# A change to a kernel

A Trainium2 kernel in Tile. Each change is traced through the code before it is run; then its result is given, and at the end why.

## The inputs

From the reference program:

~~~python
kernel_name = 'mk_seq_postln_d1_jaxref_r4_f91004'
_drawn_inputs = setup_inputs
def setup_inputs(seed: int=0):
    np.random.seed(seed)
    _w = jnp.asarray
    def _L0_attn_setup():
        import jax, jax.numpy as jnp
        import numpy as np
        B_SZ, L, D, N, R = (2, 512, 512, 128, 128)
        key = jax.random.key(seed)
        ks = jax.random.split(key, 8)
        s = lambda k, shape: jax.random.normal(k, shape, jnp.float32) * 0.02
        return {'x': jax.random.normal(ks[0], (B_SZ, L, D), jnp.float32), 'norm_w': jnp.ones((D,), jnp.float32), 'select_proj_w': s(ks[1], (D, D)), 'select_proj_b': jnp.zeros((D,), jnp.float32), 'select_gate': jnp.ones((D,), jnp.float32), 'x_proj_w': s(ks[2], (R + 2 * N, D)), 'dt_proj_w': s(ks[3], (D, R)), 'dt_proj_b': jnp.zeros((D,), jnp.float32), 'A_log': s(ks[4], (D, N)), 'D_param': jnp.ones((D,), jnp.float32), 'out_proj_w': s(ks[5], (D, D))}
    _L0_attn_in = _L0_attn_setup()
    def _L0_ffn_setup():
        import jax, jax.numpy as jnp
        import numpy as np
        DIM_IN = 512
        DIM_HIDDEN = 2048
        key = jax.random.key(seed)
        k_x, k_g, k_u, k_d = jax.random.split(key, 4)
        s_in = 1.0 / np.sqrt(DIM_IN)
        s_hid = 1.0 / np.sqrt(DIM_HIDDEN)
        x = jax.random.normal(k_x, (4, 512, DIM_IN), dtype=jnp.float32)
        w_gate = jax.random.uniform(k_g, (DIM_HIDDEN, DIM_IN), jnp.float32, -s_in, s_in)
        w_up = jax.random.uniform(k_u, (DIM_HIDDEN, DIM_IN), jnp.float32, -s_in, s_in)
        w_down = jax.random.uniform(k_d, (DIM_IN, DIM_HIDDEN), jnp.float32, -s_hid, s_hid)
        return {'x': x, 'w_gate': w_gate, 'w_up': w_up, 'w_down': w_down}
    _L0_ffn_in = _L0_ffn_setup()
    _d = {'L0_attn_x': _L0_attn_in['x'], 'L0_attn_norm_w': _L0_attn_in['norm_w'], 'L0_attn_select_proj_w': _L0_attn_in['select_proj_w'], 'L0_attn_select_proj_b': _L0_attn_in['select_proj_b'], 'L0_attn_select_gate': _L0_attn_in['select_gate'], 'L0_attn_x_proj_w': _L0_attn_in['x_proj_w'], 'L0_attn_dt_proj_w': _L0_attn_in['dt_proj_w'], 'L0_attn_dt_proj_b': _L0_attn_in['dt_proj_b'], 'L0_attn_A_log': _L0_attn_in['A_log'], 'L0_attn_D_param': _L0_attn_in['D_param'], 'L0_attn_out_proj_w': _L0_attn_in['out_proj_w'], 'L0_ffn_w_gate': _L0_ffn_in['w_gate'], 'L0_ffn_w_up': _L0_ffn_in['w_up'], 'L0_ffn_w_down': _L0_ffn_in['w_down']}
    _x0 = _d['L0_attn_x']
    _d['L0_attn_x'] = jax.random.normal(jax.random.fold_in(jax.random.key(seed), 1), (2, 1024, 512), dtype=_x0.dtype)
    del _x0
    return _d
def setup_inputs(seed=0):
    import zlib
    import numpy as np
    out = dict(_drawn_inputs(seed))
    spreads = {'L0_attn_norm_w': (1.0, 0.2),
     'L0_attn_select_proj_b': (0.0, 0.8),
     'L0_attn_select_gate': (1.0, 0.6),
     'L0_attn_dt_proj_b': (0.0, 0.8),
     'L0_attn_D_param': (1.0, 0.2)}
    factors = {'L0_attn_dt_proj_w': 8.0, 'L0_attn_A_log': 38.692}
    for name, (base, spread) in spreads.items():
        noise = np.random.default_rng([zlib.crc32(name.encode()), seed]).standard_normal(out[name].shape)
        drawn = base * np.exp(spread * noise) if base else spread * noise
        out[name] = jnp.asarray(drawn.astype(out[name].dtype))
    for name, factor in factors.items():
        out[name] = (out[name] * factor).astype(out[name].dtype)
    return out
~~~

## The kernel

This version passes the check below.

~~~python
from contextlib import ExitStack
import concourse.bass as bass
import concourse.tile as tile
from concourse import mybir
from concourse.bass import ts
from concourse.masks import make_identity
from concourse._compat import with_exitstack
FP = mybir.dt.float32
AF = mybir.ActivationFunctionType
ALU = mybir.AluOpType
PSUM = bass.MemoryType.PSUM
DRAM = bass.MemoryType.DRAM
P = 128
S = 32
TC = 256
ROUNDS = ((), (0, 1, 2), (), (), (3, 4, 5), (), (), (6, 7))
PARTS = (4, 0, 3, 3, 0, 3, 3, 0)
RMS_EPS = 1e-6
LN_EPS = 1e-5
V_NORM, V_SELB, V_GATE, V_DTB = range(4)
@with_exitstack
def kernel_body(
    ctx: ExitStack,
    tc: tile.TileContext,
    x: bass.AP,
    x_q: bass.AP,
    x_t: bass.AP,
    vecs: bass.AP,
    d_q: bass.AP,
    a_log: bass.AP,
    a_log_t: bass.AP,
    sel_t: bass.AP,
    xp_t: bass.AP,
    dtw_t: bass.AP,
    out_q: bass.AP,
    wgu_s: bass.AP,
    wd_s: bass.AP,
    out: bass.AP,
):
    nc = tc.nc
    ctx.enter_context(tc.manual_schedule())
    nc.scalar.preload_act_table_set("natural_log_exp_and_others")
    B, L, D = out.shape
    NTT = B * L // P
    N = a_log.shape[2]
    R = dtw_t.shape[0]
    NF = wgu_s.shape[0]
    NM = D // P
    NH = NF // 2
    NJ = TC // P
    HD = D // 2
    NSB = L // S
    NS = B * NSB
    SPC = TC // S
    NC = B * L // TC
    assert N == P and R == P and NM == 4
    xf = x.flatten_outer_dims().rearrange("(c p) d -> c p d", p=P)
    of = out.flatten_outer_dims().rearrange("(c p) d -> c p d", p=P)
    const = ctx.enter_context(tc.tile_pool(name="const", bufs=1))
    small = ctx.enter_context(tc.tile_pool(name="small", bufs=2))
    dram = ctx.enter_context(tc.tile_pool(name="dram", bufs=1, space=DRAM))
    dt0_d = dram.tile([NS, D], FP, name="dt0_d")
    u_d = dram.tile([B * L, D], FP, name="u_d")
    b_d = dram.tile([B * L, N], FP, name="b_d")
    ident = const.tile([P, P], FP, name="ident")
    make_identity(nc, ident)
    ones = const.tile([P, P], FP, name="ones")
    nc.gpsimd.memset(ones, 1.0)
    eps_r = const.tile([P, 1], FP, name="eps_r")
    nc.gpsimd.memset(eps_r, RMS_EPS)
    eps_l = const.tile([P, 1], FP, name="eps_l")
    nc.gpsimd.memset(eps_l, LN_EPS)
    hot = const.tile([P, S], FP, name="hot")
    nc.gpsimd.tensor_copy(hot, ident[:, 0:S])
    for g in range(1, 4):
        nc.gpsimd.tensor_tensor(hot, hot, ident[:, ts(g, S)], ALU.add)
    pick = const.tile([P, 4], FP, name="pick")
    nc.gpsimd.tensor_copy(pick, hot[:, 0:4])
    for g in range(1, 8):
        nc.gpsimd.tensor_tensor(pick, pick, hot[:, ts(g, 4)], ALU.add)
    main = tc.alloc_tile_pool(name="main", bufs=1)
    vec = main.tile([P, 4, NM], FP, name="vec")
    gate_b = main.tile([P, NM], FP, name="gate_b")
    neg = main.tile([P, 2, NM], FP, name="neg")
    a_t = main.tile([P, NM, N], FP, name="a_t")
    a_n = main.tile([P, D], FP, name="a_n")
    dq = main.tile([P, NM], FP, name="dq")
    out_w = main.tile([P, NM, D], FP, name="out_w")
    sel_w = main.tile([P, NM, D], FP, name="sel_w")
    xp_w = main.tile([P, NM, R + 2 * N], FP, name="xp_w")
    dt_w = main.tile([P, D], FP, name="dt_w")
    a_sb = main.tile([P, 3, 32, S], FP, name="a_sb")
    cz = [main.tile([P, 288], FP, name=f"cz{i}") for i in range(3)]
    pre_pool = tc.alloc_tile_pool(name="pre", bufs=1)
    step_pool = tc.alloc_tile_pool(name="step", bufs=2)
    half_pool = tc.alloc_tile_pool(name="half", bufs=2)
    post_pool = tc.alloc_tile_pool(name="post", bufs=1)
    ffn_pool = tc.alloc_tile_pool(name="ffn", bufs=1)
    ps_y = tc.alloc_tile_pool(name="ps_y", bufs=1, space=PSUM)
    ps_m = tc.alloc_tile_pool(name="ps_m", bufs=1, space=PSUM)
    ps_bu = tc.alloc_tile_pool(name="ps_bu", bufs=2, space=PSUM)
    ps_a = tc.alloc_tile_pool(name="ps_a", bufs=2, space=PSUM)
    x_tr = x_t.rearrange("(k p) t -> p k t", p=P)
    first_xT = pre_pool.tile([P, NM, TC], FP, tag="xT", name="xT_0")
    nc.sync.dma_start(first_xT, x_tr[:, :, 0:TC])
    nc.sync.dma_start(vec, vecs)
    nc.sync.dma_start(sel_w, sel_t.rearrange("(k p) e -> p k e", p=P))
    nc.sync.dma_start(xp_w, xp_t.rearrange("(k p) e -> p k e", p=P))
    nc.sync.dma_start(dt_w, dtw_t)
    nc.sync.dma_start(a_t, a_log)
    nc.sync.dma_start(a_n, a_log_t)
    nc.sync.dma_start(dq, d_q)
    nc.sync.dma_start(out_w, out_q.rearrange("(k p) e -> p k e", p=P))
    nc.gpsimd.memset(a_sb, 0.0)
    for t in cz:
        nc.gpsimd.memset(t, 0.0)
    def col(group, m):
        return vec[:, group, m : m + 1]
    for t in (a_t, a_n):
        nc.scalar.activation(t, t, AF.Exp)
        nc.gpsimd.tensor_scalar_mul(t, t, -1.0)
    nc.gpsimd.tensor_tensor(gate_b, vec[:, V_SELB, :], vec[:, V_GATE, :], ALU.mult)
    nc.gpsimd.tensor_scalar_mul(neg[:, 0, :], vec[:, V_GATE, :], -1.0)
    nc.gpsimd.tensor_scalar_mul(neg[:, 1, :], gate_b, -1.0)
    made = {}
    bank_pool = [ps_m]
    def misc(name):
        return bank_pool[0].tile([P, 512], FP, tag="m", name=name)
    def pre(c):
        if c == 0:
            xT = first_xT
        else:
            xT = pre_pool.tile([P, NM, TC], FP, tag="xT", name=f"xT_{c}")
            nc.sync.dma_start(xT, x_tr[:, :, ts(c, TC)])
        rms = pre_pool.tile([P, TC], FP, tag="rms", name=f"rms_{c}")
        low = pre_pool.tile([P, TC], FP, tag="low", name=f"low_{c}")
        dt = pre_pool.tile([P, NM, TC], FP, tag="dt", name=f"dt_{c}", bufs=2)
        u = pre_pool.tile([P, NM, TC], FP, tag="u", name=f"u_{c}")
        c_sb = pre_pool.tile([P, TC], FP, tag="c_sb", name=f"c_sb_{c}", bufs=2)
        made[c] = dt, c_sb
        xn = xT
        def matmuls(ps, w, m, rhs):
            for k in range(NM):
                nc.tensor.matmul(
                    ps[:, 0:TC], w[:, k, ts(m, P)], rhs[:, k, :],
                    start=(k == 0), stop=(k == NM - 1),
                )
                yield "H" if k + 1 < NM else "E"
        yield "E"
        yield "E"
        yield "E"
        nc.scalar.activation(u, xT, AF.Square)
        yield "P"
        ps = misc(f"ss_{c}")
        for k in range(NM):
            nc.tensor.matmul(
                ps[:, 0:TC], ones, u[:, k, :], start=(k == 0), stop=(k == NM - 1)
            )
            yield "H" if k + 1 < NM else "E"
        nc.scalar.activation(rms, ps[:, 0:TC], AF.Ln, bias=eps_r, scale=1.0 / D)
        nc.scalar.activation(rms, rms, AF.Exp, scale=-0.5)
        yield "E"
        for m in range(NM):
            nc.scalar.activation(xT[:, m, :], xT[:, m, :], AF.Copy, scale=col(V_NORM, m))
        yield "E"
        nc.gpsimd.tensor_tensor(
            xn, xT, rms.unsqueeze(1).to_broadcast([P, NM, TC]), ALU.mult
        )
        yield "E"
        yield "P"
        for m in range(NM):
            ps = misc(f"sel_{c}_{m}")
            yield from matmuls(ps, sel_w, m, xn)
            nc.scalar.activation(
                u[:, m, :], ps[:, 0:TC], AF.Relu,
                bias=neg[:, 1, m : m + 1], scale=neg[:, 0, m : m + 1],
            )
            nc.scalar.activation(
                dt[:, m, :], ps[:, 0:TC], AF.Abs, bias=gate_b[:, m : m + 1], scale=col(V_GATE, m)
            )
            yield "P" if m + 1 < NM else "E"
        yield from softplus(dt, u)
        nc.scalar.activation(dt, dt, AF.Exp, scale=-1.0)
        yield "E"
        nc.gpsimd.tensor_tensor(xn, xn, dt, ALU.mult)
        yield "E"
        yield "P"
        for g, dst in ((0, low), (2, c_sb)):
            ps = misc(f"xp_{c}_{g}")
            yield from matmuls(ps, xp_w, g, xn)
            nc.scalar.copy(dst, ps[:, 0:TC])
            yield "P"
        ps = misc(f"b_{c}")
        for j in range(NJ):
            for k in range(NM):
                nc.tensor.matmul(
                    ps[:, ts(j, N)], xn[:, k, ts(j, P)], xp_w[:, k, R : R + N],
                    start=(k == 0), stop=(k == NM - 1),
                )
            yield "H" if j + 1 < NJ else "E"
        bt = pre_pool.tile([P, NJ, N], FP, tag="bt", name=f"bt_{c}")
        nc.scalar.copy(bt, ps[:, 0:TC].rearrange("p (j n) -> p j n", j=NJ))
        nc.sync.dma_start(b_d[ts(c, TC), :].rearrange("(j p) n -> p j n", p=P), bt)
        yield "P"
        for a in range(0, NM, 2):
            ps = misc(f"z_{c}_{a}")
            for m in (a, a + 1):
                nc.tensor.matmul(
                    ps[:, ts(m - a, TC)], dt_w[:, ts(m, P)], low, start=True, stop=True
                )
                yield "H" if m == a else "E"
            for m in (a, a + 1):
                z = ps[:, ts(m - a, TC)]
                nc.scalar.activation(u[:, m, :], z, AF.Relu, bias=col(V_DTB, m))
                nc.scalar.activation(dt[:, m, :], z, AF.Abs, bias=col(V_DTB, m))
            yield "P" if a == 0 else "E"
        yield from softplus(dt, u)
        nc.gpsimd.tensor_tensor(u, dt, xn, ALU.mult)
        yield "E"
        for j in range(NJ):
            yield "P"
            ps = misc(f"uT_{c}_{j}")
            for m in range(NM):
                nc.tensor.transpose(ps[:, ts(m, P)], u[:, m, ts(j, P)], ident)
                if m == 1:
                    yield "H"
            yield "E"
            t = pre_pool.tile([P, D], FP, tag="row", name=f"uT_{c}_{j}")
            nc.scalar.copy(t, ps)
            nc.sync.dma_start(u_d[c * TC + j * P : c * TC + (j + 1) * P, :], t)
        yield "P"
        ps = misc(f"t0_{c}")
        for m in range(NM):
            nc.tensor.matmul(
                ps[0:SPC, ts(m, P)],
                dt[:, m, :].rearrange("p (s t) -> p s t", t=S)[:, :, 0], ident,
                start=True, stop=True,
            )
        yield "E"
        t = pre_pool.tile([P, D], FP, tag="row", name=f"t0_{c}")
        nc.scalar.copy(t[0:SPC, :], ps[0:SPC, :])
        nc.sync.dma_start(dt0_d[ts(c, SPC), :], t[0:SPC, :])
    def softplus(a, r):
        nc.scalar.activation(a, a, AF.Exp, scale=-1.0)
        yield "E"
        nc.scalar.activation(a, a, AF.Ln, bias=ones[:, 0:1])
        yield "E"
        nc.gpsimd.tensor_tensor(a, a, r, ALU.add)
        yield "E"
    def toks(st):
        return ts(st % SPC, S)
    prepared, carried, dus, ddts, hs, ys = {}, {}, {}, {}, {}, {}
    def load(st):
        ub = step_pool.tile([P, 2, P], FP, tag="ub", name=f"ub_{st}")
        rows = u_d[ts(st, S), :].rearrange("t (m g c) -> g t m c", g=4, c=32)
        for g in range(4):
            nc.sync.dma_start(
                ub[ts(g, S), 0, :].rearrange("t (m c) -> t m c", c=32), rows[g]
            )
            nc.sync.dma_start(ub[ts(g, S), 1, :], b_d[ts(st, S), :])
        prepared[st] = ub
        nc.gpsimd.tensor_copy(
            cz[st % 3][:, 28:284].rearrange("p (b w) -> p b w", w=32)[:, :, 0:4],
            made[st // SPC][1][:, toks(st)].rearrange("p (b t) -> p b t", t=4),
        )
        cd = step_pool.tile([P, D], FP, tag="cd", name=f"cd_{st}")
        nc.sync.dma_start(cd, dt0_d[st : st + 1, :].to_broadcast([P, D]))
        carried[st] = cd
    def carry_a(st):
        cd = carried[st]
        nc.gpsimd.tensor_tensor(cd, a_n, cd, ALU.mult)
        nc.scalar.activation(cd, cd, AF.Exp)
    def carry_h(st, i):
        if st % NSB == 0:
            return
        cd = carried[st].rearrange("p (b i e) -> p b i e", i=2, e=16)[:, :, i, :]
        last = hs[2 * (st - 1) + i][:, :, S - 1].rearrange("p (b e) -> p b e", e=16)
        nc.gpsimd.tensor_tensor(cd, cd, last, ALU.mult)
    def diag(j, part):
        h, a = j // 2, 2 * (j % 2)
        if h >= 2 * NS:
            return
        st, i = divmod(h, 2)
        name, m = divmod(part, 2)
        shape = [P, 2, 16, S]
        if name == 0:
            if m == 0:
                ddts[j] = half_pool.tile(shape, FP, tag="ddt", name=f"ddt_{j}")
            nc.gpsimd.tensor_tensor(
                ddts[j][:, m, :, :],
                made[st // SPC][0][:, a + m, toks(st)].unsqueeze(1).to_broadcast([P, 16, S]),
                hot[:, ts(i, 16)].unsqueeze(2).to_broadcast([P, 16, S]),
                ALU.mult,
            )
        else:
            if m == 0:
                dus[j] = half_pool.tile(shape, FP, tag="du", name=f"du_{j}")
            uv = prepared[st][:, 0, :].rearrange("p (m i e) -> p m i e", i=2, e=16)[:, :, i, :]
            nc.gpsimd.tensor_tensor(
                dus[j][:, m, :, :],
                uv[:, a + m, :].unsqueeze(2).to_broadcast([P, 16, S]),
                hot.unsqueeze(1).to_broadcast([P, 16, S]),
                ALU.mult,
            )
    NG = NS * 16
    def place(k):
        h, r = divmod(k, 8)
        m, pair = divmod(r, 2)
        return h, m, pair
    def decay_mm(k, b):
        h, m, pair = place(k)
        g = 2 * pair + b
        ps = ps_a.tile([P, 16, S], FP, tag="a", name=f"a_{k}_{b}")
        nc.tensor.matmul(
            ps, a_t[ts(g, 32), m, :], ddts[k // 4][ts(g, 32), m % 2, :, :],
            start=True, stop=True,
        )
        return ps
    def decay_exp(k, b, ps):
        nc.scalar.activation(
            a_sb[:, k % 3, ts(b, 16), 1:], ps[:, :, 1:], AF.Exp
        )
    def y_round(h, b):
        st, i = divmod(h, 2)
        if i == 0 and b == 0:
            ys[st] = ps_y.tile([P, 512], FP, tag="y", name=f"y_{st}")
        at = 28 + 28 * b
        for m in range(NM):
            nc.tensor.matmul(
                ys[st][ts(m, 32), ts(i, 256)], cz[st % 3][:, at : at + 32],
                hs[h][:, ts(m, 64), ts(b, 4)],
                start=(i == 0 and b == 0), stop=(i == 1 and b == 7),
                skip_group_check=True,
            )
    def y_out(st):
        tt, s = divmod(st, 4)
        if s == 0:
            yrs[tt] = post_pool.tile([P, 4, P], FP, tag="yr", name=f"yr_{tt}")
        yc = post_pool.tile([P, P, 4], FP, tag="yc", name=f"yc_{st}")
        nc.scalar.copy(yc, ys.pop(st).rearrange("p (q t) -> p q t", t=4))
        nc.gpsimd.tensor_tensor(yc, yc, pick.unsqueeze(1).to_broadcast([P, P, 4]), ALU.mult)
        nc.gpsimd.tensor_tensor(yc[:, :, 0:2], yc[:, :, 0:2], yc[:, :, 2:4], ALU.add)
        nc.gpsimd.tensor_tensor(yrs[tt][:, s, :], yc[:, :, 0], yc[:, :, 1], ALU.add)
        if s == 3:
            work.add(post(tt), front=True)
    yrs = {}
    def post(tt):
        zT = post_pool.tile([P, NM, P], FP, tag="zT", name=f"zT_{tt}")
        nc.sync.dma_start(zT, x_q.rearrange("(m p) t -> p m t", p=P)[:, :, ts(tt, P)])
        yield "E"
        yield "E"
        nc.gpsimd.tensor_tensor(zT, zT, dq.unsqueeze(2).to_broadcast([P, NM, P]), ALU.mult)
        yield "E"
        yield "P"
        ps = misc(f"zT_{tt}")
        for s in range(4):
            nc.tensor.transpose(ps[:, ts(s, P)], yrs[tt][:, s, :], ident)
            if s == 1:
                yield "H"
        yield "E"
        z = zT.rearrange("p m (s t) -> p s m t", t=S)
        nc.vector.tensor_tensor(
            z, z, ps.rearrange("p (s m t) -> p s m t", m=NM, t=S), ALU.add
        )
        x1 = post_pool.tile([P, D], FP, tag="x1", name=f"x1_{tt}", bufs=4)
        nc.sync.dma_start(x1, xf[tt])
        yield "P"
        ps = misc(f"op_{tt}")
        for half in (slice(0, 256), slice(256, 512)):
            for k in range(NM):
                nc.tensor.matmul(
                    ps[:, half], zT[:, k, :], out_w[:, k, half], start=(k == 0), stop=(k == NM - 1)
                )
                yield "H" if half.start == 0 or k + 1 < NM else "E"
        nc.vector.tensor_tensor(x1, x1, ps, ALU.add)
        yield "E"
        yield from normalize(x1, f"a{tt}")
        x1s.append(x1)
        if tt % NJ == NJ - 1:
            work.add(ffn(tt // NJ))
    def normalize(t, name):
        mv = stats_of(t, name)
        yield "E"
        rstd = deviation_of(mv, name)
        yield "E"
        nc.gpsimd.tensor_scalar(t, t, mv[:, 0:1], rstd, ALU.subtract, ALU.mult)
    x1s = []
    def ffn(c):
        rows = x1s[NJ * c : NJ * c + NJ]
        pieces = []
        def fetch(n):
            while len(pieces) < min(n, 2 * (NH + 4)):
                part, i = divmod(len(pieces), NH + 4)
                t = ffn_pool.tile([P, 2 * D], FP, tag="w", name=f"w_{c}_{part}_{i}", bufs=4)
                if i < NH:
                    nc.sync.dma_start(t, wgu_s[part * NH + i])
                else:
                    nc.sync.dma_start(t, wd_s[part, i - NH])
                pieces.append(t)
        fetch(2)
        x1T = ffn_pool.tile([P, NM, TC], FP, tag="x1T", name=f"x1T_{c}")
        for j in range(NJ):
            yield "P"
            ps = misc(f"x1T_{c}_{j}")
            for m in range(NM):
                nc.tensor.transpose(ps[:, ts(m, P)], rows[j][:, ts(m, P)], ident)
                if m == 1:
                    yield "H"
            yield "E"
            nc.scalar.copy(x1T[:, :, ts(j, P)], ps.rearrange("p (m t) -> p m t", t=P))
        for part in range(2):
            hid = ffn_pool.tile([P, NH, TC], FP, tag="hid", name=f"hid_{c}_{part}")
            ready = []
            for f in range(NH):
                at = part * (NH + 4) + f
                fetch(at + 3)
                w = pieces[at].rearrange("p (a k h) -> p a k h", a=2, k=NM)
                yield "P"
                ps = misc(f"gu_{c}_{part}_{f}")
                for a in range(2):
                    for k in range(NM):
                        nc.tensor.matmul(
                            ps[:, ts(a, TC)], w[:, a, k, :], x1T[:, k, :],
                            start=(k == 0), stop=(k == NM - 1),
                        )
                        yield "E" if a and k + 1 == NM else "H"
                gu = ffn_pool.tile([P, 2, TC], FP, tag="gu", name=f"gu_{c}_{part}_{f}", bufs=2)
                nc.scalar.copy(gu, ps.rearrange("p (a t) -> p a t", a=2))
                work.add(silu(gu, hid[:, f, :], f"{c}_{part}_{f}", ready), front=True)
            while len(ready) < NH:
                yield "E"
            for half in range(2):
                at = part * (NH + 4) + NH + 2 * half
                fetch(at + 2)
                for j in range(NJ):
                    yield "P"
                    ps = misc(f"d_{c}_{part}_{half}_{j}")
                    for f in range(NH):
                        w = pieces[at + f // 4].rearrange("p (f d) -> p f d", f=4)
                        nc.tensor.matmul(
                            ps[:, 0:HD], hid[:, f, ts(j, P)], w[:, f % 4, :],
                            start=(f == 0), stop=(f == NH - 1),
                        )
                        yield "H" if f + 1 < NH else "E"
                    row = rows[j][:, ts(half, HD)]
                    nc.vector.tensor_tensor(row, row, ps[:, 0:HD], ALU.add)
                    if part and half:
                        work.add(last(NJ * c + j, rows[j]))
                fetch(at + 4)
    def silu(gu, dst, name, ready):
        e = ffn_pool.tile([P, TC], FP, tag="e", name=f"e_{name}", bufs=2)
        g = gu[:, 0, :]
        nc.gpsimd.tensor_scalar_max(g, g, -80.0)
        nc.gpsimd.tensor_tensor(gu[:, 1, :], g, gu[:, 1, :], ALU.mult)
        yield "E"
        nc.scalar.activation(e, g, AF.Exp, scale=-1.0)
        nc.scalar.activation(e, e, AF.Ln, bias=ones[:, 0:1])
        nc.scalar.activation(e, e, AF.Exp, scale=-1.0)
        nc.gpsimd.tensor_tensor(dst, gu[:, 1, :], e, ALU.mult)
        ready.append(dst)
    def last(tt, row):
        yield "E"
        yield from normalize(row, f"f{tt}")
        nc.sync.dma_start(of[tt], row)
    def stats_of(t, name):
        stats = small.tile([P, 6], FP, tag="stats", name=f"stats_{name}")
        mv = small.tile([P, 2], FP, tag="mv", name=f"mv_{name}")
        nc.vector.bn_stats(stats, t)
        nc.vector.bn_aggr(mv, stats)
        return mv
    def deviation_of(mv, name):
        rstd = small.tile([P, 1], FP, tag="rstd", name=f"rstd_{name}")
        nc.scalar.activation(rstd, mv[:, 1:2], AF.Ln, bias=eps_l)
        nc.scalar.activation(rstd, rstd, AF.Exp, scale=-0.5)
        return rstd
    class Work:
        def __init__(self):
            self.gens, self.holder = [], None
        def add(self, gen, front=False):
            item = [gen, next(gen)]
            self.gens.insert(0, item) if front else self.gens.append(item)
            return item
        def step(self, item):
            kind = next(item[0], None)
            if kind is None:
                self.gens.remove(item)
            item[1] = kind
        def others(self):
            for item in list(self.gens):
                if item[1] == "E":
                    if self.holder is item:
                        self.holder = None
                    self.step(item)
        def tensor(self):
            if self.holder is not None:
                if self.holder[1] != "H":
                    return False
                self.step(self.holder)
                return True
            for item in self.gens:
                if item[1] == "P":
                    self.holder = item
                    self.step(item)
                    return True
            return False
        def finish(self, item):
            while item in self.gens:
                self.others()
                self.tensor()
    work = Work()
    def run(gen):
        for _ in gen:
            pass
    run(pre(0))
    load(0)
    carry_a(0)
    for part in range(4):
        diag(0, part)
    diag(1, 0)
    for b in range(2):
        decay_exp(0, b, decay_mm(0, b))
    pres, credit = {}, 0
    for k in range(NG):
        h, m, pair = place(k)
        st, i = divmod(h, 2)
        r = k % 8
        work.others()
        if r == 0:
            hs[h] = half_pool.tile([P, 256, S], FP, tag="h", name=f"h_{h}")
            if i == 1 and st:
                y_out(st - 1)
            if i == 0:
                if st % SPC == 0 and st // SPC + 1 < NC:
                    pres[st // SPC + 1] = work.add(pre(st // SPC + 1), front=True)
                if st + 1 < NS:
                    if (st + 1) % SPC == 0:
                        work.finish(pres[(st + 1) // SPC])
                    load(st + 1)
        bu = ps_bu.tile([P, 32, S], FP, tag="bu", name=f"bu_{k}")
        nxt = []
        for b in range(2):
            g = 2 * pair + b
            nc.tensor.matmul(
                bu[:, ts(b, 16), :], prepared[st][ts(g, 32), 1, :],
                dus[k // 4][ts(g, 32), m % 2, :, :],
                start=True, stop=True,
            )
            if k + 1 < NG:
                nxt.append(decay_mm(k + 1, b))
        if nxt:
            decay_exp(k + 1, 0, nxt[0])
        if st % NSB:
            left = carried[st].rearrange("p (b i e) -> p b i e", i=2, e=16)
            first = bu[:, :, 0].rearrange("p (b e) -> p b e", e=16)
            at = 4 * m + 2 * pair
            nc.vector.tensor_tensor(first, first, left[:, at : at + 2, i, :], ALU.add)
        if nxt:
            decay_exp(k + 1, 1, nxt[1])
        nc.vector.tensor_tensor_scan(
            hs[h][:, ts(r, 32), :].rearrange("p q t -> p (q t)"),
            a_sb[:, k % 3, :, :].rearrange("p q t -> p (q t)"),
            bu.rearrange("p q t -> p (q t)"),
            0.0, ALU.mult, ALU.add,
        )
        if h:
            for b in ROUNDS[r]:
                y_round(h - 1, b)
        credit = min(credit + PARTS[r], 6)
        while PARTS[r] and credit > 0 and work.tensor():
            credit -= 1
        j, r4 = divmod(k, 4)
        if r4 == 3:
            diag(j + 2, 0)
        else:
            diag(j + 1, r4 + 1)
        if r == 1:
            if i == 0 and st:
                carry_h(st, 1)
            if i == 1 and st + 1 < NS:
                carry_h(st + 1, 0)
        if r == 5 and i == 0 and st + 1 < NS:
            carry_a(st + 1)
    for j in range(8):
        y_round(2 * NS - 1, j)
    y_out(NS - 1)
    ps_a.release()
    ps_bu.release()
    bank_pool[0] = tc.alloc_tile_pool(name="ps_m2", bufs=6, space=PSUM)
    while work.gens:
        work.others()
        work.tensor()
    for pool in (
        bank_pool[0], ps_m, ps_y, ffn_pool, post_pool, half_pool, step_pool, pre_pool, main
    ):
        pool.release()
def _laid_out(i):
    import numpy as np
    a = {k: np.asarray(v) for k, v in i.items()}
    d, n = a["L0_attn_A_log"].shape
    x = a["L0_attn_x"]
    def columns(v):
        return v.reshape(d // P, P).T
    q = np.arange(d).reshape(d // P, 4, 2, 16).transpose(0, 2, 1, 3).reshape(-1)
    gu = np.stack([a["L0_ffn_w_gate"], a["L0_ffn_w_up"]])
    gu = gu.reshape(2, -1, P, d // P, P).transpose(1, 4, 0, 3, 2).reshape(-1, P, 2 * d)
    wd = a["L0_ffn_w_down"].T.reshape(2, 2, 4, P, 2, d // 2)
    wd = wd.transpose(0, 4, 1, 3, 2, 5).reshape(2, 4, P, 2 * d)
    vecs = np.stack(
        [
            columns(a["L0_attn_norm_w"]),
            columns(a["L0_attn_select_proj_b"]),
            columns(a["L0_attn_select_gate"]),
            columns(a["L0_attn_dt_proj_b"]),
        ],
        axis=1,
    )
    return {
        "x": x,
        "x_q": x.reshape(-1, d).T[q],
        "x_t": x.reshape(-1, d).T,
        "vecs": vecs,
        "d_q": columns(a["L0_attn_D_param"][q]),
        "a_log": a["L0_attn_A_log"].reshape(d // P, P, n).transpose(1, 0, 2),
        "a_log_t": a["L0_attn_A_log"].T,
        "sel_t": a["L0_attn_select_proj_w"].T,
        "xp_t": a["L0_attn_x_proj_w"].T,
        "dtw_t": a["L0_attn_dt_proj_w"].T,
        "out_q": a["L0_attn_out_proj_w"].T[q],
        "wgu_s": gu,
        "wd_s": wd,
    }
def kernel(**inputs):
    import numpy as _np
    import concourse.bacc as _bacc
    import concourse.tile as _tile
    from concourse import mybir as _mybir
    from concourse.bass_utils import run_bass_kernel_spmd as _run
    nc = _bacc.Bacc("TRN2", target_bir_lowering=False, num_devices=1)
    arrays, args = {}, []
    for name, a in _laid_out(inputs).items():
        a = _np.ascontiguousarray(a)
        arrays[f"in_{name}_dram"] = a
        args.append(nc.dram_tensor(f"in_{name}_dram", a.shape, _mybir.dt.from_np(a.dtype), kind="ExternalInput").ap())
    shape = arrays["in_x_dram"].shape
    args.append(nc.dram_tensor("out_0_dram", shape, _mybir.dt.float32, kind="ExternalOutput").ap())
    with _tile.TileContext(nc) as tc:
        kernel_body(tc, *args)
    r = _run(nc, [arrays], core_ids=[0])
    return r.results[0]["out_0_dram"]
~~~

## The check

Each version is built for the chip and then run in the instruction-level simulator with its race detector on. The run must end, and the outputs must be finite and agree with the reference within bounds. A version can fail by a data race, a semaphore race, a deadlock, NaN or inf, wrong values, a read of memory that it has not written, or a refusal by the build. The simulator fills memory that was never written with NaN and refuses most reads of bytes that still belong to an earlier tile. Tile gives a tile its slot at its first write; tiles of one tag take their slots in the order in which the code first writes them, while other ready work may be reordered; a deadlock over slots is found when the kernel is built. The race detector takes semaphore waits and drains, with what follows from them, as order. Queue order serves between TensorE's matmuls and transposes, except in the row-tile case below; on another engine it does not order a compute instruction's write after an earlier compute instruction's read, whatever the distance. It also counts as data races, when nothing orders them, two engines on one PSUM bank and 32-partition quadrant, reads included; two matmuls from different row tiles of one tiling mode into one bank and quadrant; and two Pool instructions in which different Q7 cores both read or both write the same 16 partitions, the cores being counted from each operand's start partition. A wait on an engine's compute instruction covers its earlier compute instructions. Most reads of SBUF or PSUM bytes last written under another tensor's name are refused, padding included.

## Change 1, to the kernel above

~~~diff
--- before.py
+++ after.py
@@ -91,15 +91,15 @@
     dt_w = main.tile([P, D], FP, name="dt_w")
     a_sb = main.tile([P, 3, 32, S], FP, name="a_sb")
     cz = [main.tile([P, 288], FP, name=f"cz{i}") for i in range(3)]
+    post_pool = tc.alloc_tile_pool(name="post", bufs=1)
+    ffn_pool = tc.alloc_tile_pool(name="ffn", bufs=1)
     pre_pool = tc.alloc_tile_pool(name="pre", bufs=1)
     step_pool = tc.alloc_tile_pool(name="step", bufs=2)
     half_pool = tc.alloc_tile_pool(name="half", bufs=2)
-    post_pool = tc.alloc_tile_pool(name="post", bufs=1)
-    ffn_pool = tc.alloc_tile_pool(name="ffn", bufs=1)
     ps_y = tc.alloc_tile_pool(name="ps_y", bufs=1, space=PSUM)
     ps_m = tc.alloc_tile_pool(name="ps_m", bufs=1, space=PSUM)
-    ps_bu = tc.alloc_tile_pool(name="ps_bu", bufs=2, space=PSUM)
-    ps_a = tc.alloc_tile_pool(name="ps_a", bufs=2, space=PSUM)
+    bank_pool = [tc.alloc_tile_pool(name="ps_m0", bufs=6, space=PSUM)]
+    hid_pool = [ffn_pool]
     x_tr = x_t.rearrange("(k p) t -> p k t", p=P)
     first_xT = pre_pool.tile([P, NM, TC], FP, tag="xT", name="xT_0")
     nc.sync.dma_start(first_xT, x_tr[:, :, 0:TC])
@@ -116,14 +116,13 @@
         nc.gpsimd.memset(t, 0.0)
     def col(group, m):
         return vec[:, group, m : m + 1]
-    for t in (a_t, a_n):
-        nc.scalar.activation(t, t, AF.Exp)
-        nc.gpsimd.tensor_scalar_mul(t, t, -1.0)
     nc.gpsimd.tensor_tensor(gate_b, vec[:, V_SELB, :], vec[:, V_GATE, :], ALU.mult)
     nc.gpsimd.tensor_scalar_mul(neg[:, 0, :], vec[:, V_GATE, :], -1.0)
     nc.gpsimd.tensor_scalar_mul(neg[:, 1, :], gate_b, -1.0)
+    def decay():
+        for t in (a_t, a_n):
+            nc.scalar.activation(t, t, AF.Exp)
     made = {}
-    bank_pool = [ps_m]
     def misc(name):
         return bank_pool[0].tile([P, 512], FP, tag="m", name=name)
     def pre(c):
@@ -163,10 +162,13 @@
         for m in range(NM):
             nc.scalar.activation(xT[:, m, :], xT[:, m, :], AF.Copy, scale=col(V_NORM, m))
         yield "E"
-        nc.gpsimd.tensor_tensor(
-            xn, xT, rms.unsqueeze(1).to_broadcast([P, NM, TC]), ALU.mult
-        )
-        yield "E"
+        if c == 0:
+            decay()
+        for a in (slice(0, 2), slice(2, 4)):
+            nc.gpsimd.tensor_tensor(
+                xn[:, a, :], xT[:, a, :], rms.unsqueeze(1).to_broadcast([P, 2, TC]), ALU.mult
+            )
+            yield "E"
         yield "P"
         for m in range(NM):
             ps = misc(f"sel_{c}_{m}")
@@ -182,8 +184,9 @@
         yield from softplus(dt, u)
         nc.scalar.activation(dt, dt, AF.Exp, scale=-1.0)
         yield "E"
-        nc.gpsimd.tensor_tensor(xn, xn, dt, ALU.mult)
-        yield "E"
+        for a in (slice(0, 2), slice(2, 4)):
+            nc.gpsimd.tensor_tensor(xn[:, a, :], xn[:, a, :], dt[:, a, :], ALU.mult)
+            yield "E"
         yield "P"
         for g, dst in ((0, low), (2, c_sb)):
             ps = misc(f"xp_{c}_{g}")
@@ -215,8 +218,9 @@
                 nc.scalar.activation(dt[:, m, :], z, AF.Abs, bias=col(V_DTB, m))
             yield "P" if a == 0 else "E"
         yield from softplus(dt, u)
-        nc.gpsimd.tensor_tensor(u, dt, xn, ALU.mult)
-        yield "E"
+        for a in (slice(0, 2), slice(2, 4)):
+            nc.gpsimd.tensor_tensor(u[:, a, :], dt[:, a, :], xn[:, a, :], ALU.mult)
+            yield "E"
         for j in range(NJ):
             yield "P"
             ps = misc(f"uT_{c}_{j}")
@@ -228,6 +232,10 @@
             t = pre_pool.tile([P, D], FP, tag="row", name=f"uT_{c}_{j}")
             nc.scalar.copy(t, ps)
             nc.sync.dma_start(u_d[c * TC + j * P : c * TC + (j + 1) * P, :], t)
+            if c == 0 and j == 0:
+                load(0)
+                diag(0, 0)
+                diag(0, 1)
         yield "P"
         ps = misc(f"t0_{c}")
         for m in range(NM):
@@ -245,8 +253,9 @@
         yield "E"
         nc.scalar.activation(a, a, AF.Ln, bias=ones[:, 0:1])
         yield "E"
-        nc.gpsimd.tensor_tensor(a, a, r, ALU.add)
-        yield "E"
+        for m in (slice(0, 2), slice(2, 4)):
+            nc.gpsimd.tensor_tensor(a[:, m, :], a[:, m, :], r[:, m, :], ALU.add)
+            yield "E"
     def toks(st):
         return ts(st % SPC, S)
     prepared, carried, dus, ddts, hs, ys = {}, {}, {}, {}, {}, {}
@@ -263,13 +272,16 @@
             cz[st % 3][:, 28:284].rearrange("p (b w) -> p b w", w=32)[:, :, 0:4],
             made[st // SPC][1][:, toks(st)].rearrange("p (b t) -> p b t", t=4),
         )
-        cd = step_pool.tile([P, D], FP, tag="cd", name=f"cd_{st}")
-        nc.sync.dma_start(cd, dt0_d[st : st + 1, :].to_broadcast([P, D]))
-        carried[st] = cd
+        if st % NSB:
+            cd = step_pool.tile([P, D], FP, tag="cd", name=f"cd_{st}")
+            nc.sync.dma_start(cd, dt0_d[st : st + 1, :].to_broadcast([P, D]))
+            carried[st] = cd
     def carry_a(st):
+        if st % NSB == 0:
+            return
         cd = carried[st]
         nc.gpsimd.tensor_tensor(cd, a_n, cd, ALU.mult)
-        nc.scalar.activation(cd, cd, AF.Exp)
+        nc.scalar.activation(cd, cd, AF.Exp, scale=-1.0)
     def carry_h(st, i):
         if st % NSB == 0:
             return
@@ -318,7 +330,7 @@
         return ps
     def decay_exp(k, b, ps):
         nc.scalar.activation(
-            a_sb[:, k % 3, ts(b, 16), 1:], ps[:, :, 1:], AF.Exp
+            a_sb[:, k % 3, ts(b, 16), 1:], ps[:, :, 1:], AF.Exp, scale=-1.0
         )
     def y_round(h, b):
         st, i = divmod(h, 2)
@@ -382,22 +394,30 @@
         mv = stats_of(t, name)
         yield "E"
         rstd = deviation_of(mv, name)
-        yield "E"
-        nc.gpsimd.tensor_scalar(t, t, mv[:, 0:1], rstd, ALU.subtract, ALU.mult)
+        off = small.tile([P, 1], FP, tag="off", name=f"off_{name}")
+        yield "E"
+        nc.gpsimd.tensor_scalar(off, mv[:, 0:1], rstd, -1.0, ALU.mult, ALU.mult)
+        nc.scalar.activation(t, t, AF.Identity, bias=off, scale=rstd)
     x1s = []
     def ffn(c):
         rows = x1s[NJ * c : NJ * c + NJ]
+        order = ["g0", "g1", "d0", "d1"] if hid_pool[0] is not ffn_pool else ["g0", "d0", "g1", "d1"]
+        sources = []
+        for what in order:
+            part = int(what[1])
+            if what[0] == "g":
+                sources += [wgu_s[part * NH + i] for i in range(NH)]
+            else:
+                sources += [wd_s[part, i] for i in range(4)]
         pieces = []
         def fetch(n):
-            while len(pieces) < min(n, 2 * (NH + 4)):
-                part, i = divmod(len(pieces), NH + 4)
-                t = ffn_pool.tile([P, 2 * D], FP, tag="w", name=f"w_{c}_{part}_{i}", bufs=4)
-                if i < NH:
-                    nc.sync.dma_start(t, wgu_s[part * NH + i])
-                else:
-                    nc.sync.dma_start(t, wd_s[part, i - NH])
-                pieces.append(t)
-        fetch(2)
+            while len(pieces) < min(n, len(sources)):
+                i = len(pieces)
+                pieces.append(
+                    ffn_pool.tile([P, 2 * D], FP, tag="w", name=f"w_{c}_{i}", bufs=4)
+                )
+                nc.sync.dma_start(pieces[i], sources[i])
+        fetch(3)
         x1T = ffn_pool.tile([P, NM, TC], FP, tag="x1T", name=f"x1T_{c}")
         for j in range(NJ):
             yield "P"
@@ -408,30 +428,34 @@
                     yield "H"
             yield "E"
             nc.scalar.copy(x1T[:, :, ts(j, P)], ps.rearrange("p (m t) -> p m t", t=P))
-        for part in range(2):
-            hid = ffn_pool.tile([P, NH, TC], FP, tag="hid", name=f"hid_{c}_{part}")
-            ready = []
-            for f in range(NH):
-                at = part * (NH + 4) + f
-                fetch(at + 3)
-                w = pieces[at].rearrange("p (a k h) -> p a k h", a=2, k=NM)
-                yield "P"
-                ps = misc(f"gu_{c}_{part}_{f}")
-                for a in range(2):
-                    for k in range(NM):
-                        nc.tensor.matmul(
-                            ps[:, ts(a, TC)], w[:, a, k, :], x1T[:, k, :],
-                            start=(k == 0), stop=(k == NM - 1),
-                        )
-                        yield "E" if a and k + 1 == NM else "H"
-                gu = ffn_pool.tile([P, 2, TC], FP, tag="gu", name=f"gu_{c}_{part}_{f}", bufs=2)
-                nc.scalar.copy(gu, ps.rearrange("p (a t) -> p a t", a=2))
-                work.add(silu(gu, hid[:, f, :], f"{c}_{part}_{f}", ready), front=True)
+        hids, at = {}, 0
+        for what in order:
+            part = int(what[1])
+            if what[0] == "g":
+                hid = hid_pool[0].tile([P, NH, TC], FP, tag="hid", name=f"hid_{c}_{part}")
+                hids[part] = hid, []
+                for f in range(NH):
+                    fetch(at + 3)
+                    w = pieces[at].rearrange("p (a k h) -> p a k h", a=2, k=NM)
+                    at += 1
+                    yield "P"
+                    ps = misc(f"gu_{c}_{part}_{f}")
+                    for a in range(2):
+                        for k in range(NM):
+                            nc.tensor.matmul(
+                                ps[:, ts(a, TC)], w[:, a, k, :], x1T[:, k, :],
+                                start=(k == 0), stop=(k == NM - 1),
+                            )
+                            yield "E" if a and k + 1 == NM else "H"
+                    gu = ffn_pool.tile([P, 2, TC], FP, tag="gu", name=f"gu_{c}_{part}_{f}", bufs=2)
+                    nc.scalar.copy(gu, ps.rearrange("p (a t) -> p a t", a=2))
+                    work.add(silu(gu, hid[:, f, :], f"{c}_{part}_{f}", hids[part][1]), front=True)
+                continue
+            hid, ready = hids[part]
             while len(ready) < NH:
                 yield "E"
             for half in range(2):
-                at = part * (NH + 4) + NH + 2 * half
-                fetch(at + 2)
+                fetch(at + 4)
                 for j in range(NJ):
                     yield "P"
                     ps = misc(f"d_{c}_{part}_{half}_{j}")
@@ -445,8 +469,8 @@
                     row = rows[j][:, ts(half, HD)]
                     nc.vector.tensor_tensor(row, row, ps[:, 0:HD], ALU.add)
                     if part and half:
-                        work.add(last(NJ * c + j, rows[j]))
-                fetch(at + 4)
+                        work.add(last(NJ * c + j, rows[j]), front=True)
+                at += 2
     def silu(gu, dst, name, ready):
         e = ffn_pool.tile([P, TC], FP, tag="e", name=f"e_{name}", bufs=2)
         g = gu[:, 0, :]
@@ -455,6 +479,7 @@
         yield "E"
         nc.scalar.activation(e, g, AF.Exp, scale=-1.0)
         nc.scalar.activation(e, e, AF.Ln, bias=ones[:, 0:1])
+        yield "E"
         nc.scalar.activation(e, e, AF.Exp, scale=-1.0)
         nc.gpsimd.tensor_tensor(dst, gu[:, 1, :], e, ALU.mult)
         ready.append(dst)
@@ -512,11 +537,13 @@
         for _ in gen:
             pass
     run(pre(0))
-    load(0)
-    carry_a(0)
-    for part in range(4):
-        diag(0, part)
+    diag(0, 2)
+    diag(0, 3)
     diag(1, 0)
+    bank_pool.pop().release()
+    bank_pool.append(ps_m)
+    ps_bu = tc.alloc_tile_pool(name="ps_bu", bufs=2, space=PSUM)
+    ps_a = tc.alloc_tile_pool(name="ps_a", bufs=2, space=PSUM)
     for b in range(2):
         decay_exp(0, b, decay_mm(0, b))
     pres, credit = {}, 0
@@ -566,7 +593,9 @@
             for b in ROUNDS[r]:
                 y_round(h - 1, b)
         credit = min(credit + PARTS[r], 6)
-        while PARTS[r] and credit > 0 and work.tensor():
+        for _ in range(min(credit, 4) if PARTS[r] else 0):
+            if not work.tensor():
+                break
             credit -= 1
         j, r4 = divmod(k, 4)
         if r4 == 3:
@@ -586,12 +615,13 @@
     ps_a.release()
     ps_bu.release()
     bank_pool[0] = tc.alloc_tile_pool(name="ps_m2", bufs=6, space=PSUM)
+    for pool in (half_pool, step_pool, pre_pool):
+        pool.release()
+    hid_pool[0] = tc.alloc_tile_pool(name="hid", bufs=2)
     while work.gens:
         work.others()
         work.tensor()
-    for pool in (
-        bank_pool[0], ps_m, ps_y, ffn_pool, post_pool, half_pool, step_pool, pre_pool, main
-    ):
+    for pool in (bank_pool[0], ps_m, ps_y, hid_pool[0], ffn_pool, post_pool, main):
         pool.release()
 def _laid_out(i):
     import numpy as np
~~~

### Trace

1. Hunks in order.
- SBUF pools: `post`, `ffn` now precede `pre`, `step`, `half`. PSUM: `ps_m0` (bufs=6, tag `m`) replaces `ps_bu`, `ps_a` at the start; `hid_pool` is new.
- Negation of `a_t`, `a_n` removed; `decay()` keeps the Exp.
- `pre`: `decay()` at c=0; three GpSimd products split into m 0:2 and 2:4; `load(0)`, `diag(0, 0)`, `diag(0, 1)` move inside `pre(0)` at j=0.
- `softplus`: add split in two.
- `load`, `carry_a`: `cd` skipped when `st % NSB == 0`; `scale=-1.0` in `carry_a` and `decay_exp`.
- `normalize`: new tile `off`, ScalarE Identity.
- `ffn`: `order`, `sources`, `fetch(3)`, `fetch(at + 4)`, `hid` from `hid_pool[0]`, `last` at the front. Tags `w` (4), `hid` (1 or 2), `gu`, `e` (2).
- `silu`: one more `yield "E"`.
- Prologue: `ps_m0` released, `ps_bu`, `ps_a` allocated.
- Credit loop capped at 4 steps.
- Tail: `half`, `step`, `pre` released; pool `hid` (bufs=2).

2. Sizes. B=2, L=1024, NSB=32, NS=64, SPC=8, NC=8, NJ=2, NH=8, NG=1024.

3. PSUM banks. Start: `ps_y` 1 + `ps_m` 1 + `ps_m0` 6 = 8. Loop: `bu` is 32×32×4 = 4096 bytes, 2 banks × 2 = 4; `a` is 1 bank × 2; total 1+1+4+2 = 8. The Trainium skill, "PSUM — Partial Sum Buffer", gives 8 banks per partition. Do two row tiles share a bank? `bu[:, ts(b, 16), :]` is one bank per b, and each `decay_mm` has its own tile. Tail: 1+1+6 = 8. Releases run in reverse order of allocation in both memories; `ps_m` is empty until the loop's `misc` calls use it.

4. Signs. `a_t` now holds +exp(A_log). `decay_mm` gives +|A|·dt and `decay_exp` takes Exp of its negative, the former value. `carry_a` forms `a_n`·dt0 and negates likewise. `a_t` and `a_n` have no other readers. `decay()` runs inside `pre(0)`, after their DMAs and before `decay_mm(0, b)`.

5. Early `load(0)`. It reads `u_d` rows 0:32, written by the DMA just above it (rows 0:128), and `b_d` rows 0:32 and `made[0][1]`, written earlier in `pre(0)`. The `dt0_d` read would be too early here, but `if st % NSB:` skips it at st=0. `diag(0, 0)` and `diag(0, 1)` read `made[0][0]`, final after the second `softplus`. `load` and `diag` are defined before `run(pre(0))`.

6. Missing `carried[0]`, `carried[32]`. `carry_a` and `carry_h` return early, and the loop reads `carried[st]` under `if st % NSB`. Tag `cd`, 2 slots: cd_33 is made at st=32, long after cd_31's last reader.

7. `normalize`. `off` = mean·rstd·(−1); Identity gives t·rstd + off = (t − mean)·rstd. The Trainium skill, "ScalarE: Activation LUTs", lists identity as a filler in every table set, so the preloaded set serves. All operands are fp32 SBUF starting at partition 0. Slots: `mv`, `rstd` now live to the Identity. Could three `normalize` be open? Two `last` plus one `post` would need a coincidence within three `others` rounds. `last(j=0)` and `last(j=1)` are 8 tensor steps apart, at most 4 per trip, so they overlap by one round at most. Possible, not shown.

8. Weight slots, order g0,d0,g1,d1. Pieces 0–7 gate, 8–11 down, 12–19 gate, 20–23 down. At gate f, `fetch(at + 3)` makes pieces up to at+2, whose slot held at−2, already consumed. After g0, at=8 and pieces 0–9 exist; `fetch(12)` adds 10, 11 in the slots of 6, 7, consumed. Half 0 reads 8, 9. At=10: `fetch(14)` adds 12, 13 in the slots of 8, 9, whose matmuls are all written. g1 starts at 12: `fetch(15)` adds 14 over 10, consumed. At=22: capped at 24. `wd_s[part, i]` index 2·half + f//4 matches `pieces[at + f // 4]`.

9. Order g0,g1,d0,d1. Pieces 0–15 gate, 16–19, 20–23. At=16: adds 18, 19 over 14, 15. At=18: adds 20, 21 over 16, 17. At=20: adds 22, 23 over 18, 19. `hid` has 2 slots in pool `hid` for both parts.

10. Which order does each `ffn` take? `work.add` calls `next(gen)`, so `order` is fixed then, while `hid` is allocated later. `post(15)` is added by the final `y_out`, and `ffn(7)` is added from it in the tail loop, after `hid_pool[0]` changed: new order, two slots. An `ffn(6)` still running keeps the old order and would take `hid_6_1` from the new pool, after d0; one live tile at a time. `released pre_pool`: `pre(7)` was finished by `work.finish` at st=55.

11. Do two `ffn` overlap on tag `w` or `x1T`? One chunk is 128 trips with 16 credits per 8, 256 in all. Demand: `ffn` about 8+144+72, `pre` about 50, two `post` about 24: near 300, above 256. A backlog carries over. `tensor()` takes the first "P" in `gens`, so the older `ffn` has priority, but `ffn(c+1)` runs `fetch(3)` at its add, one piece more than before.

12. Follow that. When `ffn(c+1)` is added while `ffn(c)` is mid-stream, it takes 3 `w` tiles that stay unread until its gate phase. Recount of step 11: a gate f costs 8 tensor steps (P then 7 H; the last E is resumed by `others`), 16×8 = 128; down 8 groups × 8 = 64; x1T 2×2 = 4; `ffn` = 196. `pre`: 4+16+8+2+4+4+1 = 39. `post`: 2+8 = 10, twice 20. Total 255 against 256 credits. Step 11's 300 was wrong.

13. Are all 256 credits usable? r=0 earns 4, spends up to 4; r=2,3,5,6 earn 3. A group ending in "E" blocks `tensor()` until the next trip. An 8-step group fits 4+4 only with carried credit; trips of 4,3,3,3,3 spend 8 as 3+3+2, the spare carried and later spent at 4 per trip. Five active trips at cap 4: two groups need 4 to 5 trips. So about two groups per 8 trips, 32 per chunk. Groups: 24 of 8 steps plus about 19 shorter ones (`pre` 13, x1T 2, `post` 4), each ending a trip's spending: trips needed at least 24×2 + 19 + 2 = 69 of 80, but at 4 per trip the 8-step groups need 192 credits, and credit saturates at 6 during short groups. Short groups of 1–2 steps waste credit; the wait on `ready` also grows by a round. The margin of 1 credit cannot absorb this, so a backlog builds.

14. With backlog: `ffn(c+1)` holds 3 of 4 `w` slots. If `ffn(c)` still has pieces to fetch, its down half needs two pieces alternately across j=0,1 with one slot left; its matmuls precede those of `ffn(c+1)` on TensorE. With `fetch(2)` two slots remained, enough for `fetch(at + 2)`. Now `fetch(at + 4)` with 3 held cannot be met. If `ffn(c)` has fetched all 24 (its last half, or at=20), the overlap is harmless: the new DMAs only wait.

15. Weighing. Steps 3–6 and 8–10 close; step 7's overlap is possible, not shown. The main open risk is step 14: it needs `ffn(c)` to lag by more than its last 32 steps when `ffn(c+1)` is added. The cap of 4 removes the former bursts of up to 6 steps, and lag accumulates over seven chunks; in the tail `ffn(7)` starts about 20 steps in. The exact interleaving was not run out, but demand of 255 against 256 with losses points to that lag. Forecast: a slot deadlock on tag `w`, found at build.

Verdict before the run: it deadlocks (chance of passing: 42 in 100).

### Result

The version deadlocked.

~~~text
DeadlockException: Deadlock detected!
Tile w_3_2_11921 (needed by I-11922, InstDMACopy from kernel.py::419) is waiting for a slot of tag 'w' of pool 'ffn' (bufs=4); all of that tag's slots are held by w_2_22_11545, w_2_23_11547, w_3_0_11917, w_3_1_11919.
Tile d_2_1_1_1_12341 (needed by I-12342, InstMatmult from kernel.py::464) is waiting for a slot of tag 'm' of pool 'ps_m' (bufs=1); all of that tag's slots are held by z_5_2_12319.
If the tiles on a line above must be live at the same time, raise bufs= for their tag or give some of them another tag.
  line 676, in kernel: with _tile.TileContext(nc) as tc:
~~~

## Why change 1 failed

Another version passed the same check. Against the failing version:

~~~diff
--- before.py
+++ after.py
@@ -398,7 +398,7 @@
         yield "E"
         nc.gpsimd.tensor_scalar(off, mv[:, 0:1], rstd, -1.0, ALU.mult, ALU.mult)
         nc.scalar.activation(t, t, AF.Identity, bias=off, scale=rstd)
-    x1s = []
+    x1s, finished = [], [0]
     def ffn(c):
         rows = x1s[NJ * c : NJ * c + NJ]
         order = ["g0", "g1", "d0", "d1"] if hid_pool[0] is not ffn_pool else ["g0", "d0", "g1", "d1"]
@@ -417,6 +417,8 @@
                     ffn_pool.tile([P, 2 * D], FP, tag="w", name=f"w_{c}_{i}", bufs=4)
                 )
                 nc.sync.dma_start(pieces[i], sources[i])
+        while finished[-1] < c:
+            yield "E"
         fetch(3)
         x1T = ffn_pool.tile([P, NM, TC], FP, tag="x1T", name=f"x1T_{c}")
         for j in range(NJ):
@@ -471,6 +473,7 @@
                     if part and half:
                         work.add(last(NJ * c + j, rows[j]), front=True)
                 at += 2
+        finished.append(c + 1)
     def silu(gu, dst, name, ready):
         e = ffn_pool.tile([P, TC], FP, tag="e", name=f"e_{name}", bufs=2)
         g = gu[:, 0, :]
~~~

The message reports a slot cycle found at build. The first `fetch(3)` in `ffn` runs inside `work.add(ffn(...))`, while `ffn(2)` still has its last group `d_2_1_1_1` unwritten. Tag `w` has 4 slots: `w_3_0` and `w_3_1` got those of pieces 20 and 21, so `w_3_2` needs that of `w_2_22` or `w_2_23`, both read by `d_2_1_1_1`. That group waits for the single `ps_m` slot, held by `z_5_2`.

The closing link is not printed. Likely `tc.manual_schedule()` keeps code order, so the waiting `w_3_2` DMA blocks `nc.sync`, a later `load` (`ub`, `cd`) sits behind it, and ScalarE stalls (perhaps at the Exp of `carry_a`, which needs `cd`) ahead of the activations that free `z_5_2`; the matmuls of `z_5_2` come before `d_2_1_1_1` in code order, so TensorE is already past them. The Trainium skill, "DMA: Bandwidth & Descriptors", states that a DMA's wait happens on the issuing sequencer before dispatch.

In the original kernel `fetch(2)` asked only for the slots of 20 and 21. Its third piece came after the `x1T` groups, which `tensor()` serves after the older `ffn`.

The repair cures it: `while finished[-1] < c: yield "E"` holds `fetch(3)` until `finished.append(c + 1)` of the previous `ffn`, after every reader of its pieces is written.

On a chip. The build stops while the instructions are being ordered, so no program exists and nothing reaches a chip.

The trace in hindsight. The outcome came by a partly wrong cause: step 11 found the early `fetch(3)` and the overlap, but step 14 blamed pieces still unfetched and dismissed the real case.

Step 14, "the overlap is harmless: the new DMAs only wait": `w_2_22` and `w_2_23` were fetched, and it deadlocked. "holds 3 of 4": `ffn(3)` held 2, the third waited. Step 15, "lag by more than its last 32 steps": the stuck group is the last 8. Step 13, "24 of 8 steps plus about 19 shorter": 26 and 17, so its 192 credits for the 8-step groups are 208; the 69 stands. The lag itself was a guess, confirmed at `ffn(2)`. Step 6, "long after cd_31's last reader": that reader is written in the trip just before `load(33)`; the tag is safe because `cd_32` is skipped and the readers of `cd_30` ended at st=30. Step 7, "`mv`, `rstd` now live to the Identity": `rstd` does, but the last reader of `mv` is the GpSimd product that writes `off`. The passing version keeps step 7's possible `normalize` overlap without failing in the simulator.

To carry over. When a prefetch into a shared tag is deepened and can run before the previous user's last readers are written, count held slots plus new tiles against `bufs`. Under `tc.manual_schedule()`, a DMA that waits for a slot is not harmless until the later DMAs on its issuing queue are shown not to hold up those readers, whether by data, by another engine's code order or by a slot that they wait for.
